# A change to a kernel

A Trainium2 kernel in Tile for eight cores. Each change is traced through the code before it is run; then its result is given, and at the end why.

## The inputs

From the reference program:

~~~python
kernel_name = 'mk_seq_preln_d2_jaxref_r8_a04901'
~~~

The reference program's inputs, by name, type and shape, before any split over the cores:

~~~text
L0_attn_x: bfloat16 [4, 512, 256]
L0_attn_W_q: bfloat16 [256, 256]
L0_attn_W_k: bfloat16 [256, 256]
L0_attn_W_v: bfloat16 [256, 256]
L0_attn_W_o: bfloat16 [256, 256]
L0_ffn_Wr: bfloat16 [256, 12]
L0_ffn_br: bfloat16 [12]
L0_ffn_w1: bfloat16 [12, 256, 640]
L0_ffn_b1: bfloat16 [12, 640]
L0_ffn_w2: bfloat16 [12, 640, 256]
L0_ffn_b2: bfloat16 [12, 256]
L0_ffn_Wp1: bfloat16 [256, 128]
L0_ffn_bp1: bfloat16 [128]
L0_ffn_Wp2: bfloat16 [128, 1]
L0_ffn_bp2: bfloat16 [1]
L1_attn_kv_k: bfloat16 [32, 128, 256]
L1_attn_kv_v: bfloat16 [32, 128, 256]
L1_attn_Wq: bfloat16 [256, 256]
L1_attn_Wo: bfloat16 [256, 256]
L1_ffn_gate_w: bfloat16 [8, 256]
L1_ffn_w_gate: bfloat16 [8, 256, 176]
L1_ffn_w_up: bfloat16 [8, 256, 176]
L1_ffn_w_down: bfloat16 [8, 176, 256]
L1_ffn_shgate_w: bfloat16 [256]
L1_ffn_shw_gate: bfloat16 [256, 352]
L1_ffn_shw_up: bfloat16 [256, 352]
L1_ffn_shw_down: bfloat16 [352, 256]
~~~

## The kernel

This version passes the check below. Lines that stand in the diff are not repeated here, as marked.

~~~python
import numpy as np
import concourse.bass as bass
import concourse.tile as tile
from concourse import mybir
from concourse.masks import make_identity
from contextlib import ExitStack
BF = mybir.dt.bfloat16
HF = mybir.dt.float16
F32 = mybir.dt.float32
I32 = mybir.dt.int32
ACT = mybir.ActivationFunctionType
OP = mybir.AluOpType
AX = mybir.AxisListType
GROUP = [list(range(8))]
NH = 1760
NT = 14
def input_shard_spec():
    return {"L0_attn_x": ("core_a", None, None)}
def kernel(tc, ins, outs):
    nc = tc.nc
    PE, V, A, G = nc.tensor, nc.vector, nc.scalar, nc.gpsimd
    ins = {k: v[tuple(slice(None) for _ in v.shape)] for k, v in ins.items()}
    x = ins["L0_attn_x"]
    out = outs[0][:, :, :]
    with ExitStack() as es:
        pf = es.enter_context(tc.psum_pool(name="pf", bufs=1))
        F = lambda s, d, n: pf.tile(s, d, name=n, tag="f", bufs=1)
        const = es.enter_context(tc.sbuf_pool(name="const", bufs=1))
        wp = es.enter_context(tc.sbuf_pool(name="wp", bufs=1))
        act = es.enter_context(tc.sbuf_pool(name="act", bufs=1))
        es2 = es.enter_context(ExitStack())
        early = es2.enter_context(tc.sbuf_pool(name="early", bufs=1))
        A.preload_act_table_set("natural_log_exp_and_others")
        quarter = nc.sync.snap(nc.sync.partition_id() % 4)
        xb = early.tile([128, 4, 2, 256], BF, name="xb")
        xo = x.rearrange("g (c p) d -> c p g d", p=128)
        for j in range(4):
            idx = quarter if j == 0 else nc.sync.snap((quarter + j) % 4)
            nc.sync.dma_start(out=xb[:, j, :, :], in_=xo[bass.ds(idx, 1)].rearrange("o p g d -> p (o g) d"))
        def load(name, shape, src, eng=nc.sync, dtype=BF, pool=None):
            t = (pool or wp).tile(shape, dtype, name=name)
            eng.dma_start(out=t[:], in_=src)
            return t
        kt2 = lambda a: a.rearrange("(k p) e -> p k e", p=128)
        wq = load("wq", [128, 2, 256], kt2(ins["L0_attn_W_q"]), nc.scalar, pool=early)
        wk = load("wk", [128, 2, 256], kt2(ins["L0_attn_W_k"]), nc.scalar, pool=early)
        wv = load("wv", [128, 2, 256], kt2(ins["L0_attn_W_v"]), nc.scalar, pool=early)
# ... lines 48 to 80 stand in the diff
        V.tensor_copy(idb[:], idf[:])
        idh = const.tile([128, 128], HF, name="idh")
# ... lines 83 to 88 stand in the diff
        V.reduce_sum(parm[:], idf[:].rearrange("p (a b d) -> p b a d", b=2, d=16), axis=AX.XY)
# ... lines 90 to 130 stand in the diff
        xTb = act.tile([128, 2, 2, 128], HF, name="xTb")
        mwf = act.tile([128, 2, 12], F32, name="mwf")
        mwT = act.tile([12, 2, 128], HF, name="mwT")
        qe = act.tile([128, 2, 2, 2, 128], HF, name="qe")
        b1T = act.tile([128, 60], F32, name="b1T")
        wqT = act.tile([128, 2, 256], BF, name="wqT")
        woT = act.tile([128, 2, 256], BF, name="woT")
        g9 = act.tile([128, 2, 9], F32, name="g9")
# ... lines 139 to 205 stand in the diff
            qp = pt_([128, 2, 128], F32, "qp")
# ... lines 207 to 212 stand in the diff
        def ffn(g, ph, sp, tail):
# ... lines 214 to 257 stand in the diff
            V.tensor_scalar(cmb[:, 0:8], cf[:], s2[:], 0.5, OP.mult, OP.mult)
            V.tensor_scalar(cmb[:, 8:9], sg[:], 0.25, 0.25, OP.mult, OP.add)
# ... lines 260 to 265 stand in the diff
            cbs = sp.tile([128, NT, 128], HF, name=f"cbs{g}")
            for c in range(4):
                n = min(4, NT - c * 4)
# ... lines 269 to 274 stand in the diff
                    V.tensor_copy(cbs[:, c * 4:c * 4 + n, :], cb[:])
                yield
            h3 = sp.tile([128, NT, 128], HF, name=f"h3{g}")
            for tt in range(7):
                gu = ph([128, 2, 2, 128], F32, "gu")
                rs = [128 if 2 * tt + i < 13 else 96 for i in range(2)]
                for i in range(2):
                    t = 2 * tt + i
                    cs = slice(t * 128, t * 128 + rs[i])
                    for k in range(2):
# ... lines 285 to 306 stand in the diff
            with tc.collective(replica_groups=GROUP, shared_outs=[ev[:]], sems=1) as cc:
                (recv,) = cc.sems
                cc.remote_dma_broadcast_einops(ev[:], x4[:], remote_sem=recv, repeat="R p f -> S p R f")
                cc.wait_inc(recv, 16, acquire=[ev[:]])
            ov = out.rearrange("(a b) (c p) d -> b p a c d", b=2, p=128)
            for a in range(2):
                nc.sync.dma_start(out=ov[g, :, a], in_=ev[:, a * 4:(a + 1) * 4, :])
            yield
        with tc.psum_pool(name="pre", bufs=1) as ps, tc.sbuf_pool(name="a0", bufs=1) as sp:
            T = lambda shape, dt, name: ps.tile(shape, dt, name=name, tag="t", bufs=2)
            M = lambda shape, dt, name: ps.tile(shape, dt, name=name, tag="m", bufs=3)
# ... lines 318 to 324 stand in the diff
                for k in range(2):
                    for e in range(2):
                        PE.transpose(tp[:, e, k * 128:(k + 1) * 128], w[:, k, e * 128:(e + 1) * 128], idb[:])
                wT[nm] = sp.tile([128, 2, 256], BF, name=f"w{nm}T")
                A.copy(wT[nm][:], tp[:])
            wa = sp.tile([128, 2, 256], HF, name="wa")
            wvo = sp.tile([128, 2, 256], HF, name="wvo")
            for dst, l, r in ((wa, wT["q"], wT["k"]), (wvo, wT["v"], wo)):
                mp = M([128, 2, 256], F32, "mpw")
                for d in range(2):
                    for e in range(2):
                        PE.matmul(mp[:, d, :], l[:, e, d * 128:(d + 1) * 128], r[:, e, :], start=(e == 0), stop=(e == 1))
                A.copy(dst[:], mp[:])
            wrf = sp.tile([128, 2, 12], F32, name="wrf")
            brf = sp.tile([1, 12], F32, name="brf")
            st = sp.tile([128, 2, 24], F32, name="stt")
            def ktrans(c):
                for k in range(2):
                    ktp = K([128, 512], BF, "ktp")
                    for j in range(4):
                        PE.transpose(ktp[:, j * 128:(j + 1) * 128], kraw[c][:, j, k * 128:(k + 1) * 128], idb[:])
                    if k == 0:
                        A.copy(kT1[:, k, c * 512:(c + 1) * 512], ktp[:])
                    else:
                        V.tensor_copy(kT1[:, k, c * 512:(c + 1) * 512], ktp[:])
            def l0(g):
                xnT = sp.tile([128, 2, 512], HF, name=f"xnT{g}")
                tp = T([128, 2, 4, 128], HF, "tpx")
                for k in range(2):
                    for j in range(4):
                        PE.transpose(tp[:, k, j, :], xn[:, g, j, k * 128:(k + 1) * 128], idh[:])
                V.tensor_copy(xnT[:, 0, :], tp[:, 0, :, :].rearrange("p j t -> p (j t)"))
                A.copy(xnT[:, 1, :], tp[:, 1, :, :].rearrange("p j t -> p (j t)"))
                yield
                qp = M([128, 2, 128], F32, "qp0")
                for d in range(2):
                    for k in range(2):
                        PE.matmul(qp[:, d, :], wa[:, k, d * 128:(d + 1) * 128], xnT[:, k, 0:128], start=(k == 0), stop=(k == 1))
                q2 = sp.tile([128, 2, 128], HF, name=f"q2{g}")
                V.tensor_copy(q2[:], qp[:])
                yield
                s = M([128, 512], F32, "s0")
                for k in range(2):
                    PE.matmul(s[:], q2[:, k, :], xnT[:, k, :], start=(k == 0), stop=(k == 1))
                nmx = sp.tile([128, 1], F32, name=f"nmx{g}")
                V.reduce_max(nmx[:], s[:], axis=AX.X)
                V.tensor_scalar(nmx[:], nmx[:], -1.0 / 16.0, None, OP.mult)
                p0 = sp.tile([128, 4, 128], HF, name=f"p0{g}")
                zz = sp.tile([128, 1], F32, name=f"zz{g}")
                A.activation(p0[:].rearrange("p j t -> p (j t)"), s[:], ACT.Exp, bias=nmx[:], scale=1.0 / 16.0, accum_out=zz[:])
                rz = sp.tile([128, 1], F32, name=f"rz{g}")
                V.reciprocal(rz[:], zz[:])
                yield
                tp = T([128, 4, 128], HF, "tpp")
                for j in range(4):
                    PE.transpose(tp[:, j, :], p0[:, j, :], idh[:])
                pT0 = sp.tile([128, 4, 128], HF, name=f"pT0{g}")
                V.tensor_copy(pT0[:], tp[:])
                yield
                ox = M([128, 2, 128], F32, "ox")
                for d in range(2):
                    for j in range(4):
                        PE.matmul(ox[:, d, :], xn[:, g, j, d * 128:(d + 1) * 128], pT0[:, j, :], start=(j == 0), stop=(j == 3))
                oxs = sp.tile([128, 2, 128], HF, name=f"oxs{g}")
                A.copy(oxs[:], ox[:])
                yield
                o0 = M([128, 256], F32, "o0")
                for d in range(2):
                    PE.matmul(o0[:], oxs[:, d, :], wvo[:, d, :], start=(d == 0), stop=(d == 1))
# ... lines 394 to 400 stand in the diff
                xTf = sp.tile([128, 2, 128], F32, name=f"xTf0{g}")
                V.tensor_copy(xTf[:], tp[:])
                A.copy(xTb[:, g, :, :], tp[:])
                yield
                lp = T([128, 12], F32, "lp")
                for k in range(2):
                    PE.matmul(lp[:], xTf[:, k, :], wrf[:, k, :], start=(k == 0), stop=False)
                PE.matmul(lp[:], onesf[0:1, :], brf[:], start=False, stop=True)
                lg = sp.tile([128, 12], F32, name=f"lg0{g}")
                V.tensor_copy(lg[:], lp[:])
                m8 = sp.tile([128, 8], F32, name=f"m80{g}")
                V.max(m8[:], lg[:])
                nm = sp.tile([128, 1], F32, name=f"nm0{g}")
                V.tensor_scalar(nm[:], m8[:, 0:1], -1.0, None, OP.mult)
                ex = sp.tile([128, 12], F32, name=f"ex0{g}")
                z = sp.tile([128, 1], F32, name=f"z0{g}")
                A.activation(ex[:], lg[:], ACT.Exp, bias=nm[:], accum_out=z[:])
                V.tensor_scalar(st[:, g, 12:24], lg[:], m8[:, 2:3], None, OP.is_ge)
                rz2 = sp.tile([128, 1], F32, name=f"rz2{g}")
                V.reciprocal(rz2[:], z[:])
                V.tensor_scalar(ex[:], ex[:], -1.0, None, OP.add)
                sl = sp.tile([128, 12], F32, name=f"sl0{g}")
                A.activation(sl[:], ex[:], ACT.Exp, scale=rz2[:])
                s3 = sp.tile([128, 1], F32, name=f"s3{g}")
                V.scalar_tensor_tensor(st[:, g, 0:12], sl[:], 1.0, st[:, g, 12:24], OP.mult, OP.mult, accum_out=s3[:])
                V.reciprocal(s3[:], s3[:])
                V.tensor_scalar(st[:, g, 0:12], st[:, g, 0:12], s3[:], None, OP.mult)
                yield
            gens = [l0(0), l0(1)]
            step = 0
            live = [0, 1]
            started = [True, False]
            while live:
                for g in list(live):
                    if g == 1 and step < 1:
                        continue
                    try:
                        next(gens[g])
                    except StopIteration:
                        live.remove(g)
# ... lines 441 to 449 stand in the diff
            mine = sp.tile([1, 24], F32, name="mine")
            every = sp.tile([1, 8, 24], F32, name="every")
            V.tensor_copy(mine[:], sps[:])
            with tc.collective(replica_groups=GROUP, shared_outs=[every[:]], sems=1) as cc:
# ... lines 454 to 510 stand in the diff
                s = [ps.tile([128, 2, 512], F32, name="s", tag="s", bufs=3) for _ in range(2)]
                for kk in range(4):
                    kt = kq * 4 + kk
# ... lines 514 to 522 stand in the diff
                if kq == 0:
                    og[g, hg] = ps.tile([128, 128], F32, name="og", tag="og", bufs=1)
                o = og[g, hg]
                for kk in range(4):
                    kt = kq * 4 + kk
                    for j in range(4):
                        PE.matmul(o[j * 32:(j + 1) * 32, :], vp[:, kt, hf * 8 + 2 * j + par, :], p[j // 2][:, j % 2, kk * 128:(kk + 1) * 128],
                                  start=(kt == 0), stop=(kt == 31), tile_position=(0, j * 32))
                if kq == 7:
                    osb = sp.tile([128, 128], F32, name="osb", tag="osb", bufs=2)
                    V.tensor_copy(osb[:], o[:])
                    ot = pf.tile([128, 4, 32], F32, name="ot", tag="f")
                    PE.transpose(ot[:].rearrange("p h d -> p (h d)"), osb[:], idf[:])
# ... lines 536 to 565 stand in the diff
~~~

## The check

Each version is built for the chip and then run in the instruction-level simulator with its race detector on. The run must end, and the outputs must be finite and agree with the reference within bounds. A version can fail by a data race, a semaphore race, a deadlock, NaN or inf, wrong values, a read of memory that it has not written, or a refusal by the build. The simulator fills memory that was never written with NaN and refuses most reads of bytes that still belong to an earlier tile. Tile gives a tile its slot at its first write; tiles of one tag take their slots in the order in which the code first writes them, while other ready work may be reordered; a deadlock over slots is found when the kernel is built. The race detector takes semaphore waits and drains, with what follows from them, as order. Queue order serves between TensorE's matmuls and transposes, except in the row-tile case below; on another engine it does not order a compute instruction's write after an earlier compute instruction's read, whatever the distance. It also counts as data races, when nothing orders them, two engines on one PSUM bank and 32-partition quadrant, reads included; two matmuls from different row tiles of one tiling mode into one bank and quadrant; and two Pool instructions in which different Q7 cores both read or both write the same 16 partitions, the cores being counted from each operand's start partition. A wait on an engine's compute instruction covers its earlier compute instructions. Most reads of SBUF or PSUM bytes last written under another tensor's name are refused, padding included.

## Change 1, to the kernel above

~~~diff
--- before.py
+++ after.py
@@ -48,33 +48,45 @@
         wo = load("wo", [128, 2, 256], kt2(ins["L0_attn_W_o"]), nc.scalar, pool=early)
         kf = ins["L1_attn_kv_k"].rearrange("n b d -> (n b) d").rearrange("(p t) d -> p t d", t=32)
         vf = ins["L1_attn_kv_v"].rearrange("n b d -> (n b) d").rearrange("(p t) d -> p t d", t=32)
-        kraw, vraw = [], []
+        kraw, vraw, w1, w2, bulk = [None] * 8, [None] * 8, [None] * 12, [None] * 12, []
+        def big(out_, in_):
+            d = nc.sync.dma_start(out=out_, in_=in_)
+            if len(bulk) >= 3:
+                tc.add_manual_dep(d.ins, bulk[-3].ins.name, mybir.DependencyInfo(mybir.DependencyClass.Sync, mybir.DependencyReason.DATA))
+            bulk.append(d)
+        def load_kv(dst, src, c):
+            t = early.tile([128, 4, 256], BF, name="kv", tag="kv", bufs=8)
+            big(t[:], src[:, c * 4:(c + 1) * 4, :])
+            dst[c] = t
+        def load_w(e):
+            w1[e] = wp.tile([128, 2, 640], BF, name=f"w1_{e}")
+            big(w1[e][:], kt2(ins["L0_ffn_w1"][e]))
+            w2[e] = wp.tile([128, 5, 256], BF, name=f"w2_{e}")
+            big(w2[e][:], ins["L0_ffn_w2"][e].rearrange("(t p) h -> p t h", p=128))
+        wr = load("wr", [128, 2, 12], kt2(ins["L0_ffn_Wr"]), nc.scalar)
+        br = load("br", [1, 12], ins["L0_ffn_br"].rearrange("(o e) -> o e", o=1), nc.scalar)
+        b1 = load("b1", [60, 128], ins["L0_ffn_b1"].rearrange("e (t p) -> (e t) p", p=128), nc.scalar)
+        for c in range(4):
+            load_kv(kraw, kf, c)
+        for e in range(5):
+            load_w(e)
+        for c in range(4, 8):
+            load_kv(kraw, kf, c)
+        for e in range(5, 9):
+            load_w(e)
+        b2 = load("b2", [12, 256], ins["L0_ffn_b2"])
+        wp1 = load("wp1", [128, 2, 128], kt2(ins["L0_ffn_Wp1"]))
+        bp1 = load("bp1", [1, 128], ins["L0_ffn_bp1"].rearrange("(o p) -> o p", o=1))
+        wp2 = load("wp2", [1, 128], ins["L0_ffn_Wp2"].rearrange("p o -> o p"))
+        bp2 = load("bp2", [1, 1], ins["L0_ffn_bp2"].rearrange("(p o) -> p o", o=1))
+        wq1 = load("wq1", [128, 2, 256], kt2(ins["L1_attn_Wq"]), pool=early)
+        wo1 = load("wo1", [128, 2, 256], kt2(ins["L1_attn_Wo"]), pool=early)
+        gw = load("gw", [8, 256], ins["L1_ffn_gate_w"], pool=early)
+        shg = load("shg", [1, 256], ins["L1_ffn_shgate_w"].rearrange("(o d) -> o d", o=1), pool=early)
+        for e in range(9, 12):
+            load_w(e)
         for c in range(8):
-            kr = early.tile([128, 4, 256], BF, name="kr", tag="kr", bufs=3)
-            nc.sync.dma_start(out=kr[:], in_=kf[:, c * 4:(c + 1) * 4, :])
-            kraw.append(kr)
-            if c == 1:
-                wr = load("wr", [128, 2, 12], kt2(ins["L0_ffn_Wr"]))
-                br = load("br", [1, 12], ins["L0_ffn_br"].rearrange("(o e) -> o e", o=1))
-                b1 = load("b1", [60, 128], ins["L0_ffn_b1"].rearrange("e (t p) -> (e t) p", p=128))
-                b2 = load("b2", [12, 256], ins["L0_ffn_b2"])
-        w1, w2 = [], []
-        for e in range(12):
-            w1.append(load(f"w1_{e}", [128, 2, 640], kt2(ins["L0_ffn_w1"][e])))
-            w2.append(load(f"w2_{e}", [128, 5, 256], ins["L0_ffn_w2"][e].rearrange("(t p) h -> p t h", p=128)))
-            if e == 3:
-                wp1 = load("wp1", [128, 2, 128], kt2(ins["L0_ffn_Wp1"]))
-                bp1 = load("bp1", [1, 128], ins["L0_ffn_bp1"].rearrange("(o p) -> o p", o=1))
-                wp2 = load("wp2", [1, 128], ins["L0_ffn_Wp2"].rearrange("p o -> o p"))
-                bp2 = load("bp2", [1, 1], ins["L0_ffn_bp2"].rearrange("(p o) -> p o", o=1))
-                wq1 = load("wq1", [128, 2, 256], kt2(ins["L1_attn_Wq"]), pool=early)
-                wo1 = load("wo1", [128, 2, 256], kt2(ins["L1_attn_Wo"]), pool=early)
-                gw = load("gw", [8, 256], ins["L1_ffn_gate_w"], pool=early)
-                shg = load("shg", [1, 256], ins["L1_ffn_shgate_w"].rearrange("(o d) -> o d", o=1), pool=early)
-        for c in range(8):
-            vr = early.tile([128, 4, 256], BF, name="vr", tag="vr", bufs=3)
-            nc.sync.dma_start(out=vr[:], in_=vf[:, c * 4:(c + 1) * 4, :])
-            vraw.append(vr)
+            load_kv(vraw, vf, c)
         idf = const.tile([128, 128], F32, name="idf")
         make_identity(nc, idf[:])
         idb = const.tile([128, 128], BF, name="idb")
@@ -83,6 +95,8 @@
         V.tensor_copy(idh[:], idf[:])
         onesf = const.tile([128, 128], F32, name="onesf")
         V.memset(onesf[:], 1.0)
+        onesb = const.tile([128, 16, 16], BF, name="onesb")
+        V.tensor_scalar(onesb[:], idf[:, 0:1].unsqueeze(1).to_broadcast([128, 16, 16]), 0.0, 1.0, OP.mult, OP.add)
         epst = const.tile([128, 1], F32, name="epst")
         V.memset(epst[:], 1e-5)
         parm = const.tile([128, 2], F32, name="parm")
@@ -90,41 +104,40 @@
         sel9f = const.tile([9, NT * 128], BF, name="sel9f")
         vp = wp.tile([128, 32, 16, 32], BF, name="vp")
         for c in range(4):
-            G.memset(vp[:, c * 8:(c + 1) * 8, :, 16:32], 1.0)
+            G.tensor_scalar(vp[:, c * 8:(c + 1) * 8, :, 16:32], onesb[:].unsqueeze(1).to_broadcast([128, 8, 16, 16]), 1.0, None, OP.mult)
         G.memset(sel9f[:], 1.0)
         G.affine_select(out=sel9f[:, 0:1408].rearrange("k (e i) -> k e i", e=8), in_=sel9f[:, 0:1408].rearrange("k (e i) -> k e i", e=8),
                         compare_op=OP.is_equal, fill=0.0, base=0, pattern=[[-1, 8], [0, 176]], channel_multiplier=1)
         G.affine_select(out=sel9f[:, 1408:1792], in_=sel9f[:, 1408:1792],
                         compare_op=OP.is_equal, fill=0.0, base=-8, pattern=[[0, 384]], channel_multiplier=1)
-        def rstd_act(var, n, pool, nm):
+        def rstd(var, n, pool, nm):
             ln = pool.tile([128, n, 1], F32, name=f"ln{nm}")
             A.activation(ln[:], var, ACT.Ln, bias=epst[:])
             rs = pool.tile([128, n, 1], F32, name=f"rs{nm}")
-            A.activation(rs[:], ln[:], ACT.Exp, scale=-0.5)
-            return rs
-        def rstd_newton(var, n, pool, nm):
-            ve = pool.tile([128, n, 1], F32, name=f"ve{nm}")
-            V.tensor_scalar(ve[:], var, 1e-5, None, OP.add)
-            y = pool.tile([128, n, 1], F32, name=f"ny{nm}")
-            V.tensor_scalar(y[:].bitcast(I32), ve[:].bitcast(I32), -0.5, float(0x5F3759DF), OP.mult, OP.add)
-            t = pool.tile([128, n, 1], F32, name=f"nt{nm}")
-            for _ in range(3):
-                V.tensor_mul(t[:], y[:], y[:])
-                V.tensor_mul(t[:], t[:], ve[:])
-                V.tensor_scalar(t[:], t[:], -0.5, 1.5, OP.mult, OP.add)
-                V.tensor_mul(y[:], y[:], t[:])
-            return y
-        def layernorm(xs, outs_, pool, nm, rstd):
+            ex = A.activation(rs[:], ln[:], ACT.Exp, scale=-0.5)
+            return rs, ex
+        def ln_stats(xs, pool, nm):
             n = len(xs)
-            st = pool.tile([128, n, 6], F32, name=f"st{nm}")
             mv = pool.tile([128, n, 2], F32, name=f"mv{nm}")
             for i, xx in enumerate(xs):
-                V.bn_stats(st[:, i, :], xx)
-                V.bn_aggr(mv[:, i, :], st[:, i, :])
-            rs = rstd(mv[:, :, 1:2], n, pool, nm)
+                st = pool.tile([128, 6], F32, name=f"st{nm}{i}")
+                V.bn_stats(st[:], xx)
+                V.bn_aggr(mv[:, i, :], st[:])
+            return mv
+        def ln_apply(xs, outs_, mv, pool, nm, act_from=99):
+            n = len(xs)
+            rs, ex = rstd(mv[:, :, 1:2], n, pool, nm)
+            if act_from < n:
+                nb = pool.tile([128, n, 1], F32, name=f"nb{nm}")
+                V.scalar_tensor_tensor(nb[:], mv[:, :, 0:1], -1.0, rs[:], OP.mult, OP.mult)
             for i, xx in enumerate(xs):
-                V.tensor_scalar(outs_[i], xx, mv[:, i, 0:1], rs[:, i, :], OP.subtract, OP.mult)
+                if i < act_from:
+                    V.tensor_scalar(outs_[i], xx, mv[:, i, 0:1], rs[:, i, :], OP.subtract, OP.mult)
+                else:
+                    A.activation(outs_[i], xx, ACT.Identity, bias=nb[:, i, :], scale=rs[:, i, :])
+            return ex
         kT1 = act.tile([128, 2, 4096], BF, name="kT1")
+        vbase = nc.vector.snap((nc.vector.partition_id() // 4) * 4)
         x1 = act.tile([128, 2, 256], F32, name="x1")
         x2 = act.tile([128, 2, 256], F32, name="x2")
         acc = act.tile([128, 2, 256], F32, name="acc")
@@ -139,67 +152,94 @@
         wp1f = act.tile([128, 2, 128], F32, name="wp1f")
         on = act.tile([128, 2, 256], HF, name="on")
         def moe(g, ph, py, on_act):
-            bp = py([128, 256], F32, "bp")
-            PE.matmul(bp[:], mwT[:, g, :], b2[:], start=True, stop=True)
-            V.tensor_copy(acc[:, g, :], bp[:])
-            yield
-            for e in range(12):
-                hr = act.tile([128, 5, 128], HF, name="hr", tag="hr", bufs=4)
-                for ts in ((0, 1, 2, 3), (4,)):
-                    hp = ph([128, len(ts), 128], F32, "hp")
-                    for i, t in enumerate(ts):
-                        for k in range(2):
-                            PE.matmul(hp[:, i, :], w1[e][:, k, t * 128:(t + 1) * 128], xTb[:, g, k, :], start=(k == 0), stop=(k == 1))
-                    for i, t in enumerate(ts):
-                        bb = b1T[:, e * 5 + t:e * 5 + t + 1]
-                        if on_act:
-                            A.activation(hr[:, t, :], hp[:, i, :], ACT.Relu, bias=bb)
-                        else:
-                            V.tensor_scalar(hr[:, t, :], hp[:, i, :], bb, 0.0, OP.add, OP.max)
+            def relu(hr, t, src, e):
+                bb = b1T[:, e * 5 + t:e * 5 + t + 1]
+                if on_act and t < 4:
+                    A.activation(hr[:, t, :], src, ACT.Relu, bias=bb)
+                else:
+                    V.tensor_scalar(hr[:, t, :], src, bb, 0.0, OP.add, OP.max)
+            def up(dst, e, t):
+                for k in range(2):
+                    PE.matmul(dst, w1[e][:, k, t * 128:(t + 1) * 128], xTb[:, g, k, :], start=(k == 0), stop=(k == 1))
+            def scale_add(src, e):
+                if e == 0:
+                    V.tensor_scalar(acc[:, g, :], src, mwf[:, g, e:e + 1], None, OP.mult)
+                else:
+                    V.scalar_tensor_tensor(acc[:, g, :], src, mwf[:, g, e:e + 1], acc[:, g, :], OP.mult, OP.add)
+            prev = None
+            for e in range(13):
+                if e < 12:
+                    hr = act.tile([128, 5, 128], HF, name="hr", tag="hr", bufs=7)
+                    hp = ph([128, 4, 128], F32, "hp")
+                    for t in range(4):
+                        up(hp[:, t, :], e, t)
                     yield
-                yp = py([128, 256], F32, "yp")
-                for t in range(5):
-                    PE.matmul(yp[:], hr[:, t, :], w2[e][:, t, :], start=(t == 0), stop=(t == 4))
-                V.scalar_tensor_tensor(acc[:, g, :], yp[:], mwf[:, g, e:e + 1], acc[:, g, :], OP.mult, OP.add)
-                yield
-        def gate_q(g, pt_, rstd, sp):
+                    for t in range(4):
+                        relu(hr, t, hp[:, t, :], e)
+                    yield
+                yp = py([128, 512], F32, "yp")
+                if e < 12:
+                    up(yp[:, 256:384], e, 4)
+                if prev is not None:
+                    for t in range(5):
+                        PE.matmul(yp[:, 0:256], prev[:, t, :], w2[e - 1][:, t, :], start=(t == 0), stop=(t == 4))
+                if e == 12:
+                    PE.matmul(yp[:, 256:512], mwT[:, g, :], b2[:], start=True, stop=True)
+                yield
+                if e < 12:
+                    relu(hr, 4, yp[:, 256:384], e)
+                if prev is not None:
+                    scale_add(yp[:, 0:256], e - 1)
+                if e == 12:
+                    V.tensor_add(acc[:, g, :], yp[:, 256:512], acc[:, g, :])
+                prev = hr
+                yield
+        def gate_q(g, pt_, sp, idle):
             pT = pt_([128, 2], F32, "pT")
             for k in range(2):
                 PE.matmul(pT[:, k:k + 1], acc[:, g, k * 128:(k + 1) * 128], onesf[:, 0:1], start=True, stop=True)
+            yield
             pTs = sp.tile([128, 2], F32, name=f"pTs{g}")
             V.tensor_scalar(pTs[:], pT[:], 1.0 / 512.0, None, OP.mult)
+            yield
             z1 = pt_([1, 128], F32, "z1")
             for k in range(2):
                 PE.matmul(z1[:], pTs[:, k:k + 1], wp1f[:, k, :], start=(k == 0), stop=(k == 1))
+            yield
             zm = sp.tile([1, 128], F32, name=f"zm{g}")
-            V.tensor_copy(zm[:], z1[:])
-            yield
-            zall = sp.tile([1, 8, 128], F32, name=f"zall{g}")
+            V.scalar_tensor_tensor(zm[:], bp1[:], 0.25, z1[:], OP.mult, OP.add)
+            yield
+            zall = sp.tile([1, 8, 128], F32, name="zall", tag="zall", bufs=1)
             with tc.collective(replica_groups=GROUP, shared_outs=[zall[:]], sems=1) as cc:
                 (recv,) = cc.sems
                 cc.remote_dma_broadcast_einops(zall[:], zm[:], remote_sem=recv, repeat="R p f -> S p R f")
                 cc.wait_inc(recv, 16, acquire=[zall[:]])
-            yield
-            base = nc.vector.snap((nc.vector.partition_id() // 4) * 4)
+            xs = sp.tile([128, 256], F32, name=f"xs{g}")
+            V.tensor_add(xs[:], acc[:, g, :], x1[:, g, :])
+            thr = sp.tile([1, 1], F32, name=f"thr{g}")
+            V.tensor_scalar(thr[:], bp2[:], -1.0, float(np.log(7.0 / 3.0)), OP.mult, OP.add)
+            for _ in range(idle):
+                yield
             zs = sp.tile([1, 128], F32, name=f"zs{g}")
-            V.reduce_sum(zs[:], zall[:, bass.ds(base, 4), :].rearrange("p r f -> p f r"), axis=AX.X)
-            V.tensor_add(zs[:], zs[:], bp1[:])
+            V.reduce_sum(zs[:], zall[:, bass.ds(vbase, 4), :].rearrange("p r f -> p f r"), axis=AX.X)
             z2 = sp.tile([1, 1], F32, name=f"z2{g}")
             V.scalar_tensor_tensor(zs[:], zs[:], 0.0, wp2[:], OP.max, OP.mult, accum_out=z2[:])
-            V.tensor_add(z2[:], z2[:], bp2[:])
-            V.tensor_scalar(z2[:], z2[:], float(np.log(7.0 / 3.0)), -0.8, OP.is_gt, OP.mult)
-            V.tensor_scalar(z2[:], z2[:], 1.0, None, OP.add)
+            V.tensor_scalar(z2[:], z2[:], thr[:], -0.8, OP.is_gt, OP.mult)
+            yield
             gp = pt_([128, 1], F32, "gp")
             PE.matmul(gp[:], onesf[0:1, :], z2[:], start=True, stop=True)
-            gg = sp.tile([128, 1], F32, name=f"gg{g}")
-            V.tensor_copy(gg[:], gp[:])
-            V.scalar_tensor_tensor(x2[:, g, :], acc[:, g, :], gg[:], x1[:, g, :], OP.mult, OP.add)
+            yield
+            V.scalar_tensor_tensor(x2[:, g, :], acc[:, g, :], gp[:], xs[:], OP.mult, OP.add)
+            mv = ln_stats([x2[:, g, :]], sp, f"c{g}")
+            yield
             yield
             xn2 = sp.tile([128, 256], HF, name=f"xn2{g}")
-            layernorm([x2[:, g, :]], [xn2[:]], sp, f"c{g}", rstd)
+            ln_apply([x2[:, g, :]], [xn2[:]], mv, sp, f"c{g}")
+            yield
             tp = pt_([128, 2, 128], HF, "tpx")
             for k in range(2):
                 PE.transpose(tp[:, k, :], xn2[:, k * 128:(k + 1) * 128], idh[:])
+            yield
             xT2 = sp.tile([128, 2, 128], HF, name=f"xT2{g}")
             V.tensor_copy(xT2[:], tp[:])
             yield
@@ -207,6 +247,7 @@
             for hf in range(2):
                 for k in range(2):
                     PE.matmul(qp[:, hf, :], wqT[:, k, hf * 128:(hf + 1) * 128], xT2[:, k, :], start=(k == 0), stop=(k == 1))
+            yield
             for par in range(2):
                 V.tensor_scalar(qe[:, g, :, par, :], qp[:], parm[:, par:par + 1], None, OP.mult)
             yield
@@ -214,44 +255,53 @@
             tp = ph([128, 2, 128], HF, "tpo")
             for k in range(2):
                 PE.transpose(tp[:, k, :], on[:, g, k * 128:(k + 1) * 128], idh[:])
+            yield
             onT = sp.tile([128, 2, 128], HF, name=f"onT{g}")
             V.tensor_copy(onT[:], tp[:])
             yield
             xp = ph([128, 256], F32, "xp")
             for k in range(2):
                 PE.matmul(xp[:], onT[:, k, :], woT[:, k, :], start=(k == 0), stop=(k == 1))
+            yield
             x3 = sp.tile([128, 256], F32, name=f"x3{g}")
             V.tensor_add(x3[:], xp[:], x2[:, g, :])
+            mv = ln_stats([x3[:]], sp, f"d{g}")
+            yield
             yield
             xn3 = sp.tile([128, 256], F32, name=f"xn3{g}")
-            layernorm([x3[:]], [xn3[:]], sp, f"d{g}", rstd_newton)
+            ex = ln_apply([x3[:]], [xn3[:]], mv, sp, f"d{g}")
+            if tail:
+                with tc.issue_after(ex.ins):
+                    A.preload_act_table_set("exp_and_others")
+            yield
             tp = ph([128, 2, 128], F32, "tpf")
             for k in range(2):
                 PE.transpose(tp[:, k, :], xn3[:, k * 128:(k + 1) * 128], idf[:])
+            yield
             xTb3 = sp.tile([128, 2, 128], HF, name=f"xTb3{g}")
             xTf = sp.tile([128, 2, 128], F32, name=f"xTf{g}")
-            if tail:
-                A.copy(xTb3[:], tp[:])
-            else:
-                V.tensor_copy(xTb3[:], tp[:])
             V.tensor_copy(xTf[:], tp[:])
+            V.tensor_copy(xTb3[:], tp[:])
             yield
             lp = ph([128, 9], F32, "lp")
             for k in range(2):
                 PE.matmul(lp[:], xTf[:, k, :], g9[:, k, :], start=(k == 0), stop=(k == 1))
+            yield
             lg = sp.tile([128, 9], F32, name=f"lg{g}")
             V.tensor_copy(lg[:], lp[:])
             m8 = sp.tile([128, 8], F32, name=f"m8{g}")
             V.max(m8[:], lg[:, 0:8])
             nm = sp.tile([128, 1], F32, name=f"nm{g}")
             V.tensor_scalar(nm[:], m8[:, 0:1], -1.0, None, OP.mult)
+            cf = sp.tile([128, 8], F32, name=f"cf{g}")
+            V.tensor_scalar(cf[:], lg[:, 0:8], m8[:, 1:2], None, OP.is_ge)
+            yield
+            yield
             ex = sp.tile([128, 8], F32, name=f"ex{g}")
             A.activation(ex[:], lg[:, 0:8], ACT.Exp, bias=nm[:])
             sg = sp.tile([128, 1], F32, name=f"sg{g}")
             A.activation(sg[:], lg[:, 8:9], ACT.Tanh, scale=0.5)
-            cf = sp.tile([128, 8], F32, name=f"cf{g}")
             s2 = sp.tile([128, 1], F32, name=f"s2{g}")
-            V.tensor_scalar(cf[:], lg[:, 0:8], m8[:, 1:2], None, OP.is_ge)
             V.scalar_tensor_tensor(cf[:], ex[:], 1.0, cf[:], OP.mult, OP.mult, accum_out=s2[:])
             V.reciprocal(s2[:], s2[:])
             cmb = sp.tile([128, 9], HF, name=f"cmb{g}")
@@ -260,6 +310,7 @@
             yield
             ctp = ph([9, 128], HF, "ctp")
             PE.transpose(ctp[:], cmb[:], idh[:])
+            yield
             cT = sp.tile([9, 128], HF, name=f"cT{g}")
             V.tensor_copy(cT[:], ctp[:])
             yield
@@ -269,6 +320,7 @@
                 cb = ph([128, n, 128], F32, "cb")
                 for i in range(n):
                     PE.matmul(cb[:, i, :], sel9f[:, (c * 4 + i) * 128:(c * 4 + i + 1) * 128], cT[:], start=True, stop=True)
+                yield
                 if tail:
                     A.copy(cbs[:, c * 4:c * 4 + n, :], cb[:])
                 else:
@@ -285,22 +337,25 @@
                         PE.matmul(gu[0:rs[i], 0, i, :], wg[:, k, cs], xTb3[:, k, :], start=(k == 0), stop=(k == 1))
                     for k in range(2):
                         PE.matmul(gu[0:rs[i], 1, i, :], wu[:, k, cs], xTb3[:, k, :], start=(k == 0), stop=(k == 1))
+                yield
                 parts = [(0, 2, 128)] if rs[1] == 128 else [(0, 1, 128), (1, 2, 96)]
                 for a, b, r in parts:
-                    th_ = sp.tile([128, 2, 128], HF, name=f"th{g}", tag=f"th{g}", bufs=2)
+                    sl = slice(2 * tt + a, 2 * tt + b)
+                    th_ = sp.tile([128, 2, 128], HF, name=f"th{g}", tag=f"th{g}", bufs=3)
                     A.activation(th_[0:r, a:b, :], gu[0:r, 0, a:b, :], ACT.Tanh, scale=0.5)
-                    h1 = sp.tile([128, 2, 128], HF, name=f"h1{g}", tag=f"h1{g}", bufs=2)
+                    h1 = sp.tile([128, 2, 128], HF, name=f"h1{g}", tag=f"h1{g}", bufs=3)
                     V.scalar_tensor_tensor(h1[0:r, a:b, :], th_[0:r, a:b, :], 1.0, gu[0:r, 0, a:b, :], OP.add, OP.mult)
-                    h2 = sp.tile([128, 2, 128], HF, name=f"h2{g}", tag=f"h2{g}", bufs=2)
-                    V.tensor_mul(h2[0:r, a:b, :], gu[0:r, 1, a:b, :], cbs[0:r, 2 * tt + a:2 * tt + b, :])
-                    V.tensor_mul(h3[0:r, 2 * tt + a:2 * tt + b, :], h1[0:r, a:b, :], h2[0:r, a:b, :])
+                    V.tensor_mul(h3[0:r, sl, :], h1[0:r, a:b, :], gu[0:r, 1, a:b, :])
+                    V.tensor_mul(h3[0:r, sl, :], h3[0:r, sl, :], cbs[0:r, sl, :])
                 yield
             yo = ph([128, 256], F32, "yo")
             for t in range(NT):
                 r = 128 if t < 13 else 96
                 PE.matmul(yo[:], h3[0:r, t, :], wd[0:r, t, :], start=(t == 0), stop=(t == NT - 1))
-                if t % 4 == 3:
+                if t in (4, 9):
                     yield
+                    yield
+            yield
             x4 = sp.tile([128, 256], BF, name=f"x4{g}")
             V.tensor_add(x4[:], yo[:], x3[:])
             ev = sp.tile([128, 8, 256], BF, name=f"ev{g}")
@@ -318,7 +373,9 @@
             K = lambda shape, dt, name: ps.tile(shape, dt, name=name, tag="k", bufs=2)
             xn = sp.tile([128, 2, 4, 256], HF, name="xn")
             for g in range(2):
-                layernorm([xb[:, j, g, :] for j in range(4)], [xn[:, g, j, :] for j in range(4)], sp, f"a{g}", rstd_act)
+                xs_ = [xb[:, j, g, :] for j in range(4)]
+                mv = ln_stats(xs_, sp, f"a{g}")
+                ln_apply(xs_, [xn[:, g, j, :] for j in range(4)], mv, sp, f"a{g}", act_from=2)
             wT = {}
             for nm, w in (("q", wq), ("k", wk), ("v", wv)):
                 tp = T([128, 2, 256], BF, "tpw")
@@ -394,7 +451,8 @@
                 V.scalar_tensor_tensor(x1[:, g, :], o0[:], rz[:], xb[:, 0, g, :], OP.mult, OP.add)
                 yield
                 xn1 = sp.tile([128, 256], F32, name=f"xn1{g}")
-                layernorm([x1[:, g, :]], [xn1[:]], sp, f"b{g}", rstd_act)
+                mv = ln_stats([x1[:, g, :]], sp, f"b{g}")
+                ln_apply([x1[:, g, :]], [xn1[:]], mv, sp, f"b{g}")
                 tp = T([128, 2, 128], F32, "tpf")
                 for k in range(2):
                     PE.transpose(tp[:, k, :], xn1[:, k * 128:(k + 1) * 128], idf[:])
@@ -441,9 +499,11 @@
                 if step == 0:
                     V.tensor_copy(wrf[:], wr[:])
                     V.tensor_copy(brf[:], br[:])
-                if step < 8:
-                    ktrans(step)
                 step += 1
+            V.tensor_copy(wp1f[:], wp1[:])
+            btp = T([128, 60], BF, "btp")
+            PE.transpose(btp[:], b1[:], idb[0:60, 0:60])
+            V.tensor_copy(b1T[:], btp[:])
             sps = T([1, 24], F32, "sps")
             for g in range(2):
                 PE.matmul(sps[:], onesf[:, 0:1], st[:, g, :], start=(g == 0), stop=(g == 1))
@@ -454,57 +514,66 @@
                 (recv,) = cc.sems
                 cc.remote_dma_broadcast_einops(every[:], mine[:], remote_sem=recv, repeat="R p f -> S p R f")
                 cc.wait_inc(recv, 16, acquire=[every[:]])
-            btp = T([128, 60], BF, "btp")
-            PE.transpose(btp[:], b1[:], idb[0:60, 0:60])
-            V.tensor_copy(b1T[:], btp[:])
-            tot = sp.tile([1, 24], F32, name="tot")
-            V.reduce_sum(tot[:], every[:].rearrange("p r f -> p f r"), axis=AX.X)
-            V.tensor_scalar(tot[:, 12:24], tot[:, 12:24], 1.0, None, OP.max)
-            we = sp.tile([1, 12], F32, name="we")
-            V.reciprocal(we[:], tot[:, 12:24])
-            V.tensor_mul(we[:], we[:], tot[:, 0:12])
-            wps = T([128, 12], F32, "wps")
-            PE.matmul(wps[:], onesf[0:1, :], we[:], start=True, stop=True)
+            wps = T([128, 24], F32, "wps")
+            for r in range(8):
+                PE.matmul(wps[:], onesf[0:1, :], every[:, r, :], start=(r == 0), stop=(r == 7))
             web = sp.tile([128, 12], F32, name="web")
-            V.tensor_copy(web[:], wps[:])
-            mtp = T([12, 2, 128], F32, "mtp")
+            V.tensor_scalar(web[:], wps[:, 12:24], 1.0, None, OP.max)
+            V.reciprocal(web[:], web[:])
+            V.tensor_mul(web[:], web[:], wps[:, 0:12])
             for g in range(2):
                 V.tensor_mul(mwf[:, g, :], st[:, g, 12:24], web[:])
-                PE.transpose(mtp[:, g, :], mwf[:, g, :], idf[:])
-            V.tensor_copy(mwT[:], mtp[:])
-            for _ in moe(0, M, K, True):
+            def prep():
+                mtp = T([12, 2, 128], F32, "mtp")
+                for g in range(2):
+                    PE.transpose(mtp[:, g, :], mwf[:, g, :], idf[:])
+                V.tensor_copy(mwT[:], mtp[:])
+                yield
+                for c in range(8):
+                    G.tensor_copy(vp[:, c * 4:(c + 1) * 4, :, 0:16], vraw[c][:].rearrange("p t (h d) -> p t h d", d=16))
+                for c in range(8):
+                    ktrans(c)
+                    yield
+                for dst, w in ((wqT, wq1), (woT, wo1)):
+                    tp = T([128, 2, 256], BF, "tpw1")
+                    for jt in range(2):
+                        for it in range(2):
+                            PE.transpose(tp[:, it, jt * 128:(jt + 1) * 128], w[:, jt, it * 128:(it + 1) * 128], idb[:])
+                    V.tensor_copy(dst[:], tp[:])
+                    yield
+                tp = T([128, 2, 10], BF, "tp9")
+                for k in range(2):
+                    PE.transpose(tp[:, k, 0:8], gw[:, k * 128:(k + 1) * 128], idb[0:8, 0:8])
+                    PE.transpose(tp[:, k, 8:9], shg[:, k * 128:(k + 1) * 128], idb[0:1, 0:1])
+                V.tensor_copy(g9[:], tp[:, :, 0:9])
+                yield
+            extra = prep()
+            moe_a = moe(0, M, K, True)
+            moe_b = moe(1, F, F, False)
+            done = object()
+            for n, _ in enumerate(moe_a):
+                if n % 4 == 3:
+                    next(extra, done)
+            for _ in extra:
                 pass
-            V.tensor_copy(wp1f[:], wp1[:])
-            for dst, w in ((wqT, wq1), (woT, wo1)):
-                tp = T([128, 2, 256], BF, "tpw1")
-                for jt in range(2):
-                    for it in range(2):
-                        PE.transpose(tp[:, it, jt * 128:(jt + 1) * 128], w[:, jt, it * 128:(it + 1) * 128], idb[:])
-                V.tensor_copy(dst[:], tp[:])
-            tp = T([128, 2, 10], BF, "tp9")
-            for k in range(2):
-                PE.transpose(tp[:, k, 0:8], gw[:, k * 128:(k + 1) * 128], idb[0:8, 0:8])
-                PE.transpose(tp[:, k, 8:9], shg[:, k * 128:(k + 1) * 128], idb[0:1, 0:1])
-            V.tensor_copy(g9[:], tp[:, :, 0:9])
-            for c in range(8):
-                G.tensor_copy(vp[:, c * 4:(c + 1) * 4, :, 0:16], vraw[c][:].rearrange("p t (h d) -> p t h d", d=16))
-            for _ in gate_q(0, T, rstd_act, act):
-                pass
+            for n, _ in enumerate(gate_q(0, T, act, 1)):
+                if n < 12:
+                    next(moe_b)
         es2.close()
-        fw = es.enter_context(tc.sbuf_pool(name="fw", bufs=1))
+        fw = es.enter_context(tc.sbuf_pool(name="fw", bufs=1, reuse_waits="tile"))
         wg = fw.tile([128, 2, NH], BF, name="wg")
         wu = fw.tile([128, 2, NH], BF, name="wu")
         for e in range(8):
-            nc.sync.dma_start(out=wg[:, :, e * 176:(e + 1) * 176], in_=kt2(ins["L1_ffn_w_gate"][e]))
-            nc.sync.dma_start(out=wu[:, :, e * 176:(e + 1) * 176], in_=kt2(ins["L1_ffn_w_up"][e]))
-        nc.sync.dma_start(out=wg[:, :, 1408:], in_=kt2(ins["L1_ffn_shw_gate"]))
-        nc.sync.dma_start(out=wu[:, :, 1408:], in_=kt2(ins["L1_ffn_shw_up"]))
+            big(wg[:, :, e * 176:(e + 1) * 176], kt2(ins["L1_ffn_w_gate"][e]))
+            big(wu[:, :, e * 176:(e + 1) * 176], kt2(ins["L1_ffn_w_up"][e]))
+        big(wg[:, :, 1408:], kt2(ins["L1_ffn_shw_gate"]))
+        big(wu[:, :, 1408:], kt2(ins["L1_ffn_shw_up"]))
         wd = fw.tile([128, NT, 256], BF, name="wd")
-        nc.sync.dma_start(out=wd[:, 0:11, :], in_=ins["L1_ffn_w_down"].rearrange("e h d -> (e h) d").rearrange("(t p) d -> p t d", p=128))
-        nc.sync.dma_start(out=wd[:, 11:13, :], in_=ins["L1_ffn_shw_down"][0:256].rearrange("(t p) d -> p t d", p=128))
-        nc.sync.dma_start(out=wd[0:96, 13, :], in_=ins["L1_ffn_shw_down"][256:352])
-        A.preload_act_table_set("exp_and_others")
-        with tc.psum_pool(name="pS", bufs=1) as ps, tc.sbuf_pool(name="a3", bufs=1) as sp:
+        big(wd[:, 0:11, :], ins["L1_ffn_w_down"].rearrange("e h d -> (e h) d").rearrange("(t p) d -> p t d", p=128))
+        big(wd[:, 11:13, :], ins["L1_ffn_shw_down"][0:256].rearrange("(t p) d -> p t d", p=128))
+        big(wd[0:96, 13, :], ins["L1_ffn_shw_down"][256:352])
+        with tc.psum_pool(name="pS", bufs=1, reuse_waits="tile") as ps, tc.sbuf_pool(name="a3", bufs=1, reuse_waits="tile") as sp, \
+                tc.manual_schedule(engines={mybir.EngineType.PE, mybir.EngineType.Activation, mybir.EngineType.DVE}):
             og = {}
             def scores(g, hg, kq):
                 hf, par = hg // 2, hg % 2
@@ -514,9 +583,10 @@
                     for j in range(4):
                         PE.matmul(s[j // 2][:, j % 2, kk * 128:(kk + 1) * 128], kT1[j * 32:(j + 1) * 32, hf, kt * 128:(kt + 1) * 128],
                                   qe[j * 32:(j + 1) * 32, g, hf, par, :], start=True, stop=True, tile_position=(j * 32, 0))
-                p = [sp.tile([128, 2, 512], BF, name="p", tag="p", bufs=6) for _ in range(2)]
-                for b in range(2):
-                    A.activation(p[b][:], s[b][:], ACT.Exp, scale=0.25)
+                return s
+            def expo(s):
+                p = sp.tile([128, 2, 512], BF, name="p", tag="p", bufs=6)
+                A.activation(p[:], s[:], ACT.Exp, scale=0.25)
                 return p
             def pv(g, hg, kq, p):
                 hf, par = hg // 2, hg % 2
@@ -528,6 +598,9 @@
                     for j in range(4):
                         PE.matmul(o[j * 32:(j + 1) * 32, :], vp[:, kt, hf * 8 + 2 * j + par, :], p[j // 2][:, j % 2, kk * 128:(kk + 1) * 128],
                                   start=(kt == 0), stop=(kt == 31), tile_position=(0, j * 32))
+            def norm(g, hg, kq):
+                hf, par = hg // 2, hg % 2
+                o = og[g, hg]
                 if kq == 7:
                     osb = sp.tile([128, 128], F32, name="osb", tag="osb", bufs=2)
                     V.tensor_copy(osb[:], o[:])
@@ -536,30 +609,32 @@
                     zr = sp.tile([128, 4, 1], F32, name="zr", tag="zr", bufs=2)
                     V.reciprocal(zr[:], ot[:, :, 16:17])
                     V.tensor_mul(on[:, g, :].rearrange("p (f j b d) -> p f b j d", f=2, j=4, b=2)[:, hf, par], ot[:, :, 0:16], zr[:].to_broadcast([128, 4, 16]))
-            def filler_a():
-                yield from moe(1, F, F, False)
-                yield from gate_q(1, F, rstd_newton, act)
+            def filler():
+                yield from moe_b
+                yield from gate_q(1, F, act, 7)
             units = [(g, hg, kq) for g in range(2) for hg in range(4) for kq in range(8)]
-            fill = filler_a()
-            done = object()
-            pend = None
-            for u, (g, hg, kq) in enumerate(units):
-                if u == 32:
+            fill = filler()
+            s = scores(*units[0])
+            p = [expo(s[0]), expo(s[1])]
+            for u, unit in enumerate(units):
+                if u == 31:
                     for _ in fill:
                         pass
-                    fill = None
-                p = scores(g, hg, kq)
-                if pend:
-                    pv(*pend)
-                pend = (g, hg, kq, p)
                 if u == 33:
                     fill = ffn(0, F, sp, False)
-                if fill is not None:
-                    for _ in range(2):
-                        next(fill, done)
-            pv(*pend)
-            for _ in fill:
-                pass
-        with tc.psum_pool(name="pt4", bufs=6) as ps, tc.sbuf_pool(name="a4", bufs=1) as sp:
+                if u + 1 < len(units):
+                    s = scores(*units[u + 1])
+                next(fill, done)
+                pv(*unit, p)
+                if u + 1 < len(units):
+                    p = [expo(s[0])]
+                    next(fill, done)
+                    norm(*unit)
+                    p.append(expo(s[1]))
+                else:
+                    for _ in fill:
+                        pass
+                    norm(*unit)
+        with tc.psum_pool(name="pt4", bufs=6, reuse_waits="tile") as ps, tc.sbuf_pool(name="a4", bufs=1, reuse_waits="tile") as sp:
             for _ in ffn(1, lambda s, d, n: ps.tile(s, d, name=n, tag="f4", bufs=6), sp, True):
                 pass
~~~

### Trace

**Step 1. Inventory, in diff order.**
- Loads: K and V chunks share tag `kv`, 8 bufs; `big` chains each bulk DMA to the third one back; `wr`, `br`, `b1` move to the scalar queue.
- `onesb` is new; `G.tensor_scalar` fills vp columns 16:32.
- Layernorm splits into `ln_stats` and `ln_apply`; the Newton form goes; `vbase` is snapped once.
- `moe` is pipelined over 13 trips: `hr` has 7 bufs, and `yp` is one bank holding two regions.
- `gate_q`: more yields, `zall` tag with 1 buf, new threshold algebra.
- `ffn`: more yields, `h2` gone, h3 multiplied in place, preload under `issue_after`.
- `pre`: ACT applies half of the layernorm; `wps` sums eight ranks; `prep` interleaves with `moe_a`; `moe_b` starts during `gate_q(0)`.
- Attention: `manual_schedule` on PE, ACT, DVE; `expo` and `norm` split out; pools gain `reuse_waits="tile"`.

**Step 2. Tag `kv`.** kraw 0..7 fill eight slots, so `vraw[0]` needs kraw[0] released, which follows `ktrans(0)`. In `prep` the Pool copies from vraw come before `ktrans(c)` in the code. Is that a cycle? The copies sit on Pool, while ktrans uses PE, ACT and DVE and reads kraw and `idb`, not vraw. Pool waits for the V DMA, that waits for ktrans, and ktrans waits for none of these copies on Pool. All w1/w2 loads precede vraw on sync, so moe_a's weights do not queue behind it. The manual edges name an older DMA in the same order, and the fw loads merely follow. Closed.

**Step 3. vp and onesb.** `idf[:, 0:1]` times 0 plus 1 gives 1.0, with idf written by `make_identity` first. The Pool op has SBUF operands and three free dims (8, 16, 16). Columns 0:16 come from the later copies; each core writes its own partitions. All 32 columns are written before `pv`.

**Step 4. Layernorm.** nb = -mean·rs, and ACT computes rs·x + nb, equal to (x-mean)·rs. Statistics tiles have distinct names (`sta00`, `stc00`). `ex` is the Exp instruction and is used before the name is rebound. Tanh after Ln needs another table set; the build places loads, so this costs time only.

**Step 5. moe.** e=0: hp takes tiles 0..3 (2 KiB, one bank), yp[256:384] takes tile 4, prev is None. e=1: yp[0:256] accumulates hr(0) with `w2[0]`, and `scale_add(…, 0)` initialises acc by plain multiply. e=12: `w2[11]` with hr(11), then the bias product in 256:512 is added. Does the second start destroy the first region? Each group is finished before the next starts, and the Trainium skill (PSUM) says `first_mm` clears bits, not data. The K=12 product and the K=128 ones are not row tiles of one mode. mwT is written by prep's first step at n=3, long before e=12. prep has 12 yields, moe_a 50 with 12 calls, and the remainder is drained.

**Step 6. Gate algebra.** zm = z1 + bp1/4, and four ranks sum to the old value. z2 > log(7/3) - bp2 gives 0 or -0.8; x2 = acc·gp + acc + x1 gives factor 1 or 0.2. `gp` is a PSUM pointer scalar beside two SBUF tensors, which the one-PSUM-tensor limit does not count. The eight-rank matmul sum gives both count and weight sums in every partition; web = sum/max(count,1).

**Step 7. zall with one slot.** Can a peer write the g=1 data over unread g=0 data? The second collective names it in `shared_outs`, and collectives have ready signals that peers wait for. Its slot frees after the first `reduce_sum`. Closed on those signals, although their generation is not printed.

**Step 8. Slot `f` under manual order.** pf has one `f` bank, shared by filler tiles and `ot`. If norm ran while a filler tile awaited its DVE reader, PE's `ot` would wait for that reader, which follows the reads of `ot` on DVE: deadlock. Count the filler calls completed at norm, 2(u+1).
- moe_b is advanced 12 steps beforehand (three full experts), leaving 38. Its tiles are live only after odd steps. u=7: 16, u=15: 32, both clear.
- u=23: 48, i.e. gate step 10. Steps 5..11 are the seven idle yields, so nothing is live.
- Total is 38+20=58, within 62, and u=31 drains anyway before `scores(units[32])` reads qe of g=1.
- ffn starts at u=33: 2(u-32) steps. u=39: 14, just after cT is copied. u=47: 30, after a gu pair is consumed (23..36). yo is live over 37..41, around u=51..53, with no norm there. u=55: past 42, finished. u=63: drained before norm.

So no norm meets a live `f` tile.

**Step 9. Other slots in the loop.** s: 3 bufs × 2 banks, og 1, f 1: eight banks. scores(1) needs slots 2 and 0; slot 0 was freed by `expo(s[0])`, emitted earlier. Every later trip likewise has both expos before the next scores. p: at most four live of six. og: norm's copy precedes the next kq=0 pv. Row tiles j=0..3 hit four different banks. Earlier phase: pf 1 + t 2 + m 3 + k 2 = 8.

**Step 10. ffn values.** h3 = h1·up, then ·cbs, with one PSUM input per instruction. The last part covers rows 0:96, matching the wd read. on[:, 0] is complete at u=31 before ffn(0) reads it.

**Step 11. SBUF space.** wp ≈ 96,160 B, const ≈ 5,700, act ≈ 50,500, early ≈ 27,650, a0 ≈ 26,500: about 206,500 against about 212,800. That leaves over 6 KiB, though some a0 lines are not printed. The attention phase swaps early and a0 for fw (≈21 KB) and a3 (≈30 KB), which is smaller.

**Step 12. Weighing.** No fault was found. The riskiest access is the `ot` write into the single `f` slot under fixed order; the even step parity and `gate_q(1, F, act, 7)` close it. Next are `zall` reuse and the space margin. The forecast is that the version passes.

Verdict before the run: it passes the check (chance of passing: 77 in 100).

### Result

The version passed the check.

## Why change 1 passed

A near version deadlocked:

~~~text
concourse.bass_interp.DeadlockException: Deadlock detected!
Tile ot_1565 (needed by I-1566, InstMatmult from kernel.py::605) is waiting for a slot of tag 'f' of pool 'pf' (bufs=1); all of that tag's slots are held by yp_1539.
If the tiles on a line above must be live at the same time, raise bufs= for their tag or give some of them another tag.
Core 0, ins I-1568, InstReciprocal from kernel.py::607 deadlocked waiting for instruction I-1566, InstMatmult from kernel.py::605 to complete in instruction I-1568
Core 0, ins I-1569, InstTensorTensor from kernel.py::608 deadlocked waiting for instruction I-1566, InstMatmult from kernel.py::605 to complete in instruction I-1569
[cut]
~~~

From that version to this one:

~~~diff
--- before.py
+++ after.py
@@ -599,4 +599,7 @@
                         PE.matmul(o[j * 32:(j + 1) * 32, :], vp[:, kt, hf * 8 + 2 * j + par, :], p[j // 2][:, j % 2, kk * 128:(kk + 1) * 128],
                                   start=(kt == 0), stop=(kt == 31), tile_position=(0, j * 32))
+            def norm(g, hg, kq):
+                hf, par = hg // 2, hg % 2
+                o = og[g, hg]
                 if kq == 7:
                     osb = sp.tile([128, 128], F32, name="osb", tag="osb", bufs=2)
@@ -627,8 +630,10 @@
                     p = [expo(s[0])]
                     next(fill, done)
+                    norm(*unit)
                     p.append(expo(s[1]))
                 else:
                     for _ in fill:
                         pass
+                    norm(*unit)
         with tc.psum_pool(name="pt4", bufs=6, reuse_waits="tile") as ps, tc.sbuf_pool(name="a4", bufs=1, reuse_waits="tile") as sp:
             for _ in ffn(1, lambda s, d, n: ps.tile(s, d, name=n, tag="f4", bufs=6), sp, True):
~~~

The weakest place is the single slot of tag `f` in pool `pf`. `ot` shares it with every filler tile, while `tc.manual_schedule` fixes the order on PE and DVE.

In the near version the `ot` block stood inside `pv`, after only one `next(fill, done)` of the trip. At u=7, the first unit with kq=7, that is 15 filler calls, on top of the 12 steps `moe_b` had already made: 27. Each expert takes four steps, so step 27 is the one that issues the `yp` matmuls, and their DVE reader comes in step 28.

PE then needs a slot for `ot` that `yp` holds. DVE has the reciprocal and multiply of `ot` queued ahead of the reader that would free `yp`. The message shows this: `ot_1565` waits for tag `f`, held by `yp_1539`, and I-1568 and I-1569 wait for I-1566. That u=7 is the failing unit is likely, since the message names none.

Here `norm(*unit)` follows the second `next(fill, done)`. At u=7 the count is 28 and `scale_add` has been emitted before `ot`. Both the rule and the slot holder are in the message; the order comes from the code.

On a chip. No chip run of this version is shown, and a pass in the simulator leaves that open.

The trace in hindsight. The forecast was right. Step 8 decided it and described the near version's cycle before seeing it. Its counts recompute: 50-12=38 steps, 38+20=58 within 62, gate step 10 at u=23, ffn steps 14, 30 and over 42 at u=39, 47 and 55.

Step 11 is false where it says "a3 (≈30 KB), which is smaller". The printed a3 tiles sum to about 32,800 B, so fw plus a3 is about 54,000 B, roughly equal to early plus a0. The total still fits.

Step 11 is also false where it says that some a0 lines are not printed: every line left out of the listing stands in the diff. Step 7 rested on ready signals not printed. The pass settles this for the build and simulator only.

To carry over. When a hand-ordered schedule interleaves a generator with a tile that shares its one-slot tag, count the generator steps at each insertion point and check that the current holder's last reader is already emitted.
